# A change to a kernel

A Trainium2 kernel in raw Bass. Each change is traced through the code before it is run; then its result is given, and at the end why.

## The inputs

From the reference program:

~~~python
kernel_name = 'mk_flamingo_gated_d1_seqx_r8_662c69'
~~~

The reference program's inputs, by name, type and shape:

~~~text
x: float32 [16, 128, 256]
ctx_2048: float32 [16, 128, 256]
g_xattn: float32 [1]
g_ffn: float32 [1]
L0_xattn_Wq: float32 [256, 256]
L0_xattn_bq: float32 [256]
L0_xattn_Wkv: float32 [256, 512]
L0_xattn_bkv: float32 [512]
L0_xattn_Wp: float32 [256, 256]
L0_xattn_bp: float32 [256]
L0_ffn_router_w: float32 [32, 256]
L0_ffn_expert_bias: float32 [32]
L0_ffn_gate_w: float32 [32, 128, 256]
L0_ffn_up_w: float32 [32, 128, 256]
L0_ffn_down_w: float32 [32, 256, 128]
L0_ffn_shared_gate_w: float32 [128, 256]
L0_ffn_shared_up_w: float32 [128, 256]
L0_ffn_shared_down_w: float32 [256, 128]
~~~

## The kernel

This version passes the check below.

~~~python
from contextlib import ExitStack
import numpy as np
import concourse.bass as bass
from concourse import mybir
ALU = mybir.AluOpType
ACT = mybir.ActivationFunctionType
AX = mybir.AxisListType
F32 = mybir.dt.float32
BF16 = mybir.dt.bfloat16
F16 = mybir.dt.float16
U8 = mybir.dt.uint8
U16 = mybir.dt.uint16
P = 128
ROUND = 1.5 * 2.0 ** 23
OFFSET = 1024.0
class Stage:
    def __init__(self, sem, step=1):
        self.sem, self.step, self.count = sem, step, 0
    def mark(self, instruction):
        instruction.then_inc(self.sem, self.step)
        self.count += self.step
        return self.sem, self.count
class Engine:
    def __init__(self, eng):
        self.eng, self.seen = eng, {}
    def need(self, *steps):
        for step in steps:
            if step is None:
                continue
            sem, value = step
            if self.seen.get(id(sem), 0) < value:
                self.seen[id(sem)] = value
                self.eng.wait_ge(sem, value)
        return self.eng
def build(nc, io):
    T, D = io["x"].shape
    H, HD = 16, D // 16
    E, S4 = io["router_wT"].shape[1], 4
    I = io["gateT"].shape[2]
    NT, C = T // P, D // P
    PAIRS = H // 2
    NE = E + 1
    LN255 = float(np.log(np.float64(255.0)))
    with ExitStack() as ctx:
        scopes = [ctx]
        def sb(name, shape, dt=F32):
            return scopes[-1].enter_context(nc.sbuf_tensor(name, shape, dt))
        def open_scope():
            scopes.append(ExitStack())
        def close_scope():
            scopes.pop().close()
        def stage(name, step=1):
            return Stage(ctx.enter_context(nc.semaphore(name)), step)
        pe, dve, act, pool, sp = (Engine(e) for e in (nc.tensor, nc.vector, nc.scalar, nc.gpsimd, nc.sync))
        x_sb = sb("x_sb", [P, NT, D])
        xn = sb("xn", [P, NT, D])
        xT = sb("xT", [P, C, T])
        cT = sb("cT", [P, C, T])
        wq = sb("wq", [P, C, D])
        wkv = sb("wkv", [P, C, 2 * D])
        wp = sb("wp", [P, C, D])
        rows = sb("rows", [1, 3 * D + 2])
        bv = sb("bv", [P, C])
        wr = sb("wr", [P, C, E])
        eb = sb("eb", [1, E])
        ones = sb("ones", [1, P])
        ident = sb("ident", [P, P])
        ident_b = sb("ident_b", [P, P], BF16)
        ident_h = sb("ident_h", [P, P], F16)
        gates = sb("gates", [P, 2])
        less_offset = sb("less_offset", [P, 1])
        S_ps = ctx.enter_context(nc.psum_tensor("S_ps", [P, 3, 2, 512], F32))
        T_ps = ctx.enter_context(nc.psum_tensor("T_ps", [P, 1, 512], F32))
        O_ps = ctx.enter_context(nc.psum_tensor("O_ps", [P, 2, D], F32))
        ld_x = stage("ld_x", 16)
        ld_w = stage("ld_w", 16)
        ld_c = stage("ld_c", 16)
        ld_l = stage("ld_l", 16)
        got_x = ld_x.mark(nc.sync.dma_start(x_sb[:], io["x"].rearrange("(n p) d -> p n d", p=P)))
        for src, dst in ((io["wq"], wq), (io["wkv"], wkv)):
            got_w = ld_w.mark(nc.sync.dma_start(dst[:], src.rearrange("(c p) d -> p c d", p=P)))
        got_w = ld_w.mark(nc.sync.dma_start(rows[:], io["rows"]))
        got_w = ld_w.mark(nc.sync.dma_start(bv[:], io["bv"]))
        got_c = ld_c.mark(nc.scalar.dma_start(cT[:], io["ctxT"].rearrange("(c p) t -> p c t", p=P)))
        got_l = ld_l.mark(nc.scalar.dma_start(wp[:], io["wp"].rearrange("(c p) d -> p c d", p=P)))
        got_l = ld_l.mark(nc.scalar.dma_start(wr[:], io["router_wT"].rearrange("(c p) e -> p c e", p=P)))
        got_l = ld_l.mark(nc.scalar.dma_start(eb[:], io["expert_bias"]))
        consts = stage("consts")
        made = consts.mark(nc.gpsimd.memset(ident[:], 0.0))
        pool.need(made)
        made = consts.mark(nc.gpsimd.affine_select(out=ident[:], in_=ident[:], compare_op=ALU.not_equal, fill=1.0,
                                                   base=0, pattern=[[-1, P]], channel_multiplier=1))
        pool.need(made)
        consts.mark(nc.gpsimd.tensor_copy(ident_b[:], ident[:]))
        consts.mark(nc.gpsimd.tensor_copy(ident_h[:], ident[:]))
        consts.mark(nc.gpsimd.memset(less_offset[:], -OFFSET))
        got_const = consts.mark(nc.gpsimd.memset(ones[:], 1.0))
        chain = stage("chain")
        def then(instruction):
            dve.need(chain.mark(instruction))
        root_s = stage("root_s")
        def inverse_root(out, var, tmp, y, n):
            then(nc.vector.tensor_scalar(tmp, var, 1e-5, None, ALU.add))
            act.need((chain.sem, chain.count))
            got = root_s.mark(nc.scalar.activation(y, tmp, ACT.Sqrt))
            dve.need(got)
            then(nc.vector.reciprocal(out, y))
            then(nc.vector.tensor_tensor(out, out, tmp, ALU.mult))
            then(nc.vector.tensor_tensor(out, out, y, ALU.add))
            then(nc.vector.tensor_scalar(out, out, 0.5, None, ALU.mult))
            then(nc.vector.reciprocal(out, out))
        stats = sb("stats", [P, NT, 6])
        mv = sb("mv", [P, NT, 2])
        rstd = sb("rstd", [P, NT])
        root_t = sb("root_t", [P, NT])
        root_y = sb("root_y", [P, NT])
        normed = stage("normed")
        def layer_norm():
            for n in range(NT):
                ins = nc.vector.bn_stats(stats[:, n, :], x_sb[:, n, :])
            then(ins)
            for n in range(NT):
                ins = nc.vector.bn_aggr(mv[:, n, :], stats[:, n, :])
            then(ins)
            inverse_root(rstd[:], mv[:, :, 1], root_t[:], root_y[:], NT)
            steps = []
            for n in range(NT):
                steps.append(normed.mark(nc.vector.tensor_scalar(xn[:, n, :], x_sb[:, n, :], mv[:, n, 0:1],
                                                                 rstd[:, n:n + 1], ALU.subtract, ALU.mult)))
            return steps
        turned = stage("turned")
        turned_out = stage("turned_out")
        free = {}
        def bank(k):
            return S_ps[:, k // 2, k % 2, :]
        def turn(src, dst, ready):
            out = []
            for g in range(NT // 2):
                k = g % 2
                pe.need(got_const, ready[2 * g], ready[2 * g + 1], free.get(k))
                for c in range(C):
                    for n in range(2):
                        ins = nc.tensor.transpose(bank(k)[:, (2 * c + n) * P:(2 * c + n + 1) * P],
                                                  src[:, 2 * g + n, c * P:(c + 1) * P], ident[:])
                got = turned.mark(ins)
                act.need(got)
                step = turned_out.mark(nc.scalar.copy(dst[:, :, 2 * g * P:(2 * g + 2) * P],
                                                      bank(k).rearrange("p (c t) -> p c t", c=C)))
                free[k] = step
                out.append(step)
            return out
        dve.need(got_x)
        steps = layer_norm()
        xT_steps = turn(xn, xT, steps)
        open_scope()
        qT = sb("qT", [P, PAIRS, T], BF16)
        kT = sb("kT", [P, PAIRS, T], BF16)
        v_int = sb("v_int", [P, NT, D], BF16)
        sq = sb("sq", [P, NT, H])
        neg_sq = sb("neg_sq", [P, NT, H])
        open_scope()
        vT = sb("vT", [P, C, T])
        proj = stage("proj")
        q4 = sb("q4", [P, 2, 2, H, 4, HD], BF16)
        quant = sb("quant", [P, 2, H, HD])
        kfull = sb("kfull", [P, 2, H, HD])
        rest1 = sb("rest1", [P, 2, H, HD])
        amax = sb("amax", [P, 2, H])
        rec = sb("rec", [P, 2, H])
        sk = sb("sk", [P, 2, H])
        then(nc.vector.memset(q4[:], 0.0))
        ready4 = stage("ready4")
        turn4 = stage("turn4")
        out4 = stage("out4")
        buf4_free = [None, None]
        def heads(row, w, w0, src, src_steps, scale, dst, keep_scale, split, count):
            for g in range(NT // 2):
                k = 2 + g % 2
                b = g % 2
                pe.need(src_steps[g], got_w, got_const, free.get(k))
                for n in range(2):
                    o = bank(k)[:, n * D:(n + 1) * D]
                    for c in range(C):
                        nc.tensor.matmul(o, src[:, c, (2 * g + n) * P:(2 * g + n + 1) * P], w[:, c, w0:w0 + D],
                                         start=(c == 0), stop=False)
                    ins = nc.tensor.matmul(o, ones[:], rows[:, row * D:(row + 1) * D], start=False, stop=True)
                dve.need(proj.mark(ins))
                ps = bank(k).rearrange("p (n h d) -> p n h d", n=2, h=H)
                then(nc.vector.tensor_reduce(amax[:], ps, AX.X, ALU.max, apply_absolute_value=True))
                s = keep_scale[:, 2 * g:2 * g + 2, :] if keep_scale is not None else sk[:]
                then(nc.vector.tensor_scalar(s, amax[:], scale / 127.0, 1e-8, ALU.mult, ALU.max))
                then(nc.vector.reciprocal(rec[:], s))
                if scale != 1.0:
                    then(nc.vector.tensor_scalar(rec[:], rec[:], scale, None, ALU.mult))
                rb = rec[:].unsqueeze(3).broadcast_to([P, 2, H, HD])
                ins = nc.vector.tensor_tensor(quant[:], ps, rb, ALU.mult)
                then(ins)
                free[k] = (chain.sem, chain.count)
                then(nc.vector.tensor_scalar(quant[:], quant[:], 127.0, -127.0, ALU.min, ALU.max))
                dve.need(buf4_free[b])
                if not split:
                    for n in range(2):
                        ins = nc.vector.tensor_scalar(q4[:, b, n, :, 0:3, :],
                                                      quant[:, n].unsqueeze(2).broadcast_to([P, H, 3, HD]),
                                                      ROUND, ROUND, ALU.add, ALU.subtract)
                else:
                    then(nc.vector.tensor_scalar(quant[:], quant[:], ROUND, ROUND, ALU.add, ALU.subtract))
                    sb_ = sk[:].unsqueeze(3).broadcast_to([P, 2, H, HD])
                    then(nc.vector.tensor_tensor(kfull[:], quant[:], sb_, ALU.mult))
                    hi, mid, lo = (q4[:, b, :, :, j, :] for j in range(3))
                    then(nc.vector.tensor_copy(hi, kfull[:]))
                    then(nc.vector.tensor_tensor(rest1[:], kfull[:], hi, ALU.subtract))
                    then(nc.vector.tensor_copy(mid, rest1[:]))
                    ins = nc.vector.tensor_tensor(lo, rest1[:], mid, ALU.subtract)
                step = ready4.mark(ins)
                for n in range(2):
                    k2 = 4 + n
                    pe.need(step, free.get(k2))
                    tb = bank(k2).bitcast(BF16)
                    for pair in range(PAIRS):
                        ins = nc.tensor.transpose(tb[:, pair * P:(pair + 1) * P],
                                                  q4[:, b, n, 2 * pair:2 * pair + 2, :, :].rearrange("p h s d -> p (h s d)"),
                                                  ident_b[:])
                    act.need(turn4.mark(ins))
                    t0 = (2 * g + n) * P
                    free[k2] = out4.mark(nc.scalar.copy(dst[:, :, t0:t0 + P],
                                                        tb.rearrange("p (c t) -> p c t", c=PAIRS)))
                buf4_free[b] = (turn4.sem, turn4.count)
            return (out4.sem, out4.count)
        k_ready = heads(1, wkv, 0, cT, [got_c] * 8, 1.0, kT, None, True, 0)
        q_ready = heads(0, wq, 0, xT, xT_steps, 0.25, qT, sq, False, 1)
        then(nc.vector.tensor_scalar(neg_sq[:], sq[:], -1.0, None, ALU.mult))
        vproj = stage("vproj")
        vout = stage("vout")
        for c in range(C):
            for t in range(T // 512):
                k = t % 2
                pe.need(free.get(k))
                for d in range(C):
                    ins = nc.tensor.matmul(bank(k), wkv[:, d, D + c * P:D + (c + 1) * P],
                                           cT[:, d, t * 512:(t + 1) * 512], start=(d == 0), stop=(d == C - 1))
                act.need(vproj.mark(ins))
                free[k] = vout.mark(nc.scalar.activation(vT[:, c, t * 512:(t + 1) * 512], bank(k), ACT.Identity,
                                                         bias=bv[:, c:c + 1]))
        dve.need((vout.sem, vout.count))
        vmax = sb("vmax", [P, C])
        sv = sb("sv", [P, C])
        rv = sb("rv", [P, C])
        vTi = sb("vTi", [P, C, T], BF16)
        then(nc.vector.tensor_reduce(vmax[:], vT[:], AX.X, ALU.max, apply_absolute_value=True))
        then(nc.vector.tensor_scalar(sv[:], vmax[:], 1.0 / 127.0, 1e-8, ALU.mult, ALU.max))
        then(nc.vector.reciprocal(rv[:], sv[:]))
        for c in range(C):
            ins = nc.vector.tensor_scalar(vT[:, c, :], vT[:, c, :], rv[:, c:c + 1], 127.0, ALU.mult, ALU.min)
        then(ins)
        then(nc.vector.tensor_scalar(vT[:], vT[:], -127.0, ROUND, ALU.max, ALU.add))
        ins = nc.vector.tensor_scalar(vTi[:], vT[:], ROUND, None, ALU.subtract)
        v_round = ready4.mark(ins)
        dve.need(got_l)
        for c in range(C):
            ins = nc.vector.tensor_scalar(wp[:, c, :], wp[:, c, :], sv[:, c:c + 1], None, ALU.mult)
        then(ins)
        wp_scaled = (chain.sem, chain.count)
        for g in range(NT // 4):
            k = 2 + g % 2
            pe.need(v_round, free.get(k))
            tb = bank(k).bitcast(BF16)
            for n in range(4):
                for c in range(C):
                    ins = nc.tensor.transpose(tb[:, (2 * n + c) * P:(2 * n + c + 1) * P],
                                              vTi[:, c, (4 * g + n) * P:(4 * g + n + 1) * P], ident_b[:])
            act.need(turn4.mark(ins))
            free[k] = out4.mark(nc.scalar.copy(v_int[:, 4 * g:4 * g + 4, :], tb.rearrange("p (n d) -> p n d", n=4)))
        v_ready = (out4.sem, out4.count)
        close_scope()
        NB_E = 2
        words = sb("words", [P, NB_E, T], U16)
        pT = sb("pT", [P, 2, 2, T // 2], BF16)
        hmax = sb("hmax", [P, 4, 2])
        nbias = sb("nbias", [P, 4, 1])
        nb_t = sb("nb_t", [P, 4, 1])
        psums = sb("psums", [P, NT, H, 2])
        norm = sb("norm", [P, NT, H])
        pool.need(q_ready, k_ready, v_ready, wp_scaled)
        filled = consts.mark(nc.gpsimd.memset(words[:], 0x6400))
        heads_out = xn
        s_mm, s_max, s_bias, s_exp = stage("s_mm"), stage("s_max"), stage("s_bias"), stage("s_exp")
        s_turn, s_evac, s_pv, s_norm = stage("s_turn"), stage("s_evac"), stage("s_pv"), stage("s_norm")
        U = NT * H
        score, expd, turnd, evac, pvd, biasd = {}, {}, {}, {}, {}, {}
        normd = {}
        bytes_of = words[:].bitcast(U8).rearrange("p b (t two) -> p b t two", two=2)
        word_f16 = words[:].bitcast(F16)
        t_bank = T_ps[:, 0, :].bitcast(F16)
        def do_scores(u, half):
            t, h = divmod(u, H)
            j = 2 * u + half
            pe.need(k_ready, q_ready, expd.get(j - 3), free.get(2 * (j % 3)), free.get(2 * (j % 3) + 1))
            r = 64 * (h % 2)
            for m in range(2):
                k0 = (2 * half + m) * 512
                ins = nc.tensor.matmul(S_ps[:, j % 3, m, :], qT[r:r + 64, h // 2, t * P:(t + 1) * P],
                                       kT[r:r + 64, h // 2, k0:k0 + 512], start=True, stop=True)
            score[j] = s_mm.mark(ins)
        def do_max(u, half):
            j = 2 * u + half
            dve.need(score[j], biasd.get(u - 4))
            s_max.mark(nc.vector.tensor_reduce(hmax[:, u % 4, half:half + 1], S_ps[:, j % 3, :, :], AX.XY, ALU.max))
        def do_bias(u):
            t, h = divmod(u, H)
            dve.need((s_max.sem, s_max.count), expd.get(2 * (u - 4) + 1))
            then(nc.vector.scalar_tensor_tensor(out=nb_t[:, u % 4, :], in0=hmax[:, u % 4, 0:1],
                                                scalar=hmax[:, u % 4, 1:2], in1=neg_sq[:, t, h:h + 1],
                                                op0=ALU.max, op1=ALU.mult))
            biasd[u] = s_bias.mark(nc.vector.tensor_scalar(nbias[:, u % 4, :], nb_t[:, u % 4, :], LN255, None, ALU.add))
        def do_exp(u, half):
            t, h = divmod(u, H)
            j = 2 * u + half
            act.need(biasd[u], filled, turnd.get((u - NB_E, half)))
            expd[j] = s_exp.mark(nc.scalar.activation(
                bytes_of[:, u % NB_E, half * (T // 2):(half + 1) * (T // 2), 0:1],
                S_ps[:, j % 3, :, :].rearrange("p m (n o) -> p (m n) o", o=1), ACT.Exp,
                bias=nbias[:, u % 4, :], scale=sq[:, t, h:h + 1], accum_out=psums[:, t, h, half:half + 1]))
        def do_turn(u, half):
            pe.need(expd[2 * u + half], evac.get((u, 0)) if half else evac.get((u - 1, 1)))
            for m in range(NT // 2):
                k0 = (half * (NT // 2) + m) * P
                ins = nc.tensor.transpose(t_bank[:, m * P:(m + 1) * P], word_f16[:, u % NB_E, k0:k0 + P], ident_h[:])
            turnd[u, half] = s_turn.mark(ins)
        def do_evac(u, half):
            e = act if half == 0 else dve
            e.need(turnd[u, half], pvd.get((u - 2, half)))
            o = pT[:, u % 2, half, :]
            if half == 0:
                ins = nc.scalar.activation(o, t_bank, ACT.Identity, bias=less_offset[:])
            else:
                ins = nc.vector.tensor_scalar(o, t_bank, OFFSET, None, ALU.subtract)
            evac[u, half] = (s_evac if half else s_evac0).mark(ins)
        s_evac0 = stage("s_evac0")
        def do_pv(u, half):
            t, h = divmod(u, H)
            pe.need(evac[u, half], v_ready, normd.get(t - 1))
            for m in range(NT // 2):
                kt = half * (NT // 2) + m
                ins = nc.tensor.matmul(O_ps[:, t % 2, h * HD:(h + 1) * HD], pT[:, u % 2, half, m * P:(m + 1) * P],
                                       v_int[:, kt, h * HD:(h + 1) * HD], start=(kt == 0), stop=(kt == NT - 1))
            pvd[u, half] = s_pv.mark(ins)
        def do_norm(t):
            dve.need(pvd[t * H + H - 1, 1], expd[2 * (t * H + H - 1) + 1])
            n = norm[:, t, :]
            then(nc.vector.tensor_tensor(n, psums[:, t, :, 0], psums[:, t, :, 1], ALU.add))
            then(nc.vector.reciprocal(n, n))
            then(nc.vector.tensor_scalar(n, n, 1e-8, None, ALU.max))
            normd[t] = s_norm.mark(nc.vector.tensor_tensor(
                heads_out[:, t, :].rearrange("p (h d) -> p h d", h=H), O_ps[:, t % 2, :].rearrange("p (h d) -> p h d", h=H),
                n.unsqueeze(2).broadcast_to([P, H, HD]), ALU.mult))
        for i in range(U + 2):
            a, b = i - 1, i - 2
            if i < U:
                do_scores(i, 0)
            if 0 <= a < U:
                do_exp(a, 0)
            if i < U:
                do_max(i, 0)
            if b >= 0:
                do_turn(b, 1)
                do_evac(b, 1)
                do_pv(b, 0)
            if i < U:
                do_scores(i, 1)
                do_max(i, 1)
                do_bias(i)
            if 0 <= a < U:
                do_turn(a, 0)
                do_exp(a, 1)
                do_evac(a, 0)
            if b >= 0:
                do_pv(b, 1)
                if b % H == H - 1:
                    do_norm(b // H)
        close_scope()
        open_scope()
        for k in range(6):
            free[k] = expd[2 * U - 1]
        hT = cT
        hT_steps = turn(heads_out, hT, [normd[t] for t in range(NT)])
        s_gate = stage("s_gate")
        pe.need(expd[2 * U - 1], evac[U - 1, 1])
        ins = nc.tensor.matmul(T_ps[:, 0, 0:2], ones[:], rows[:, 3 * D:3 * D + 2], start=True, stop=True)
        act.need(s_gate.mark(ins))
        gate_step = s_gate.mark(nc.scalar.activation(gates[:], T_ps[:, 0, 0:2], ACT.Tanh))
        dve.need(gate_step)
        pe.need(wp_scaled)
        s_res = stage("s_res")
        for g in range(NT // 2):
            k = 2 + g % 2
            pe.need(hT_steps[g], free.get(k))
            for n in range(2):
                o = bank(k)[:, n * D:(n + 1) * D]
                for c in range(C):
                    nc.tensor.matmul(o, hT[:, c, (2 * g + n) * P:(2 * g + n + 1) * P], wp[:, c, :],
                                     start=(c == 0), stop=False)
                ins = nc.tensor.matmul(o, ones[:], rows[:, 2 * D:3 * D], start=False, stop=True)
            dve.need(proj.mark(ins))
            xo = x_sb[:, 2 * g:2 * g + 2, :].rearrange("p n d -> p (n d)")
            free[k] = s_res.mark(nc.vector.scalar_tensor_tensor(out=xo, in0=bank(k), scalar=gates[:, 0:1], in1=xo,
                                                                op0=ALU.mult, op1=ALU.add))
        dve.need((s_res.sem, s_res.count), (turned.sem, turned.count))
        steps = layer_norm()
        x2_steps = turn(xn, xT, steps)
        lg = sb("lg", [P, NT, E])
        sc = sb("sc", [P, NT, E])
        t1 = sb("t1", [P, NT, E])
        t2 = sb("t2", [P, NT, E])
        SENT = -3.0e38
        choose = sb("choose", [P, NT, E + 8])
        chosen = sb("chosen", [P, NT, E + 8])
        top = sb("top", [P, NT, 8])
        prob = sb("prob", [P, NT, NE])
        psum1 = sb("psum1", [P, NT])
        bank_lg = bank(4)
        s_lg = stage("s_lg")
        pe.need(got_l, free.get(4))
        for n in range(NT):
            pe.need(x2_steps[n // 2])
            for c in range(C):
                ins = nc.tensor.matmul(bank_lg[:, n * E:(n + 1) * E], xT[:, c, n * P:(n + 1) * P], wr[:, c, :],
                                       start=(c == 0), stop=(c == C - 1))
        lg_done = s_lg.mark(ins)
        pe.need(free.get(5))
        ins = nc.tensor.matmul(bank(5)[:, 0:E], ones[:], eb[:], start=True, stop=True)
        eb_done = s_lg.mark(ins)
        dve.need(eb_done)
        ps_lg = bank_lg.rearrange("p (n e) -> p n e", n=NT)
        then(nc.vector.tensor_copy(lg[:], ps_lg))
        then(nc.vector.tensor_scalar(t1[:], lg[:], -1.0, None, ALU.mult))
        then(nc.vector.tensor_tensor(t1[:], lg[:], t1[:], ALU.min))
        act.need((chain.sem, chain.count))
        s_rt = stage("s_rt")
        act.need(s_rt.mark(nc.scalar.activation(t2[:], t1[:], ACT.Exp)))
        got = s_rt.mark(nc.scalar.activation(t1[:], t2[:], ACT.Ln, bias=1.0))
        dve.need(got)
        then(nc.vector.scalar_tensor_tensor(out=t1[:], in0=lg[:], scalar=0.0, in1=t1[:], op0=ALU.max, op1=ALU.add))
        act.need((chain.sem, chain.count))
        got = s_rt.mark(nc.scalar.activation(t2[:], t1[:], ACT.Sqrt))
        dve.need(got)
        then(nc.vector.tensor_scalar(t2[:], t2[:], 1e-18, None, ALU.max))
        then(nc.vector.reciprocal(sc[:], t2[:]))
        then(nc.vector.tensor_tensor(sc[:], sc[:], t1[:], ALU.mult))
        then(nc.vector.tensor_tensor(sc[:], sc[:], t2[:], ALU.add))
        then(nc.vector.tensor_scalar(sc[:], sc[:], 0.5, None, ALU.mult))
        then(nc.vector.memset(choose[:], SENT))
        then(nc.vector.tensor_tensor(choose[:, :, 0:E], sc[:], bank(5)[:, 0:E].unsqueeze(1).broadcast_to([P, NT, E]),
                                     ALU.add))
        for n in range(NT):
            ins = nc.vector.max(top[:, n, :], choose[:, n, :])
        then(ins)
        then(nc.vector.memset(top[:, :, S4:8], SENT))
        for n in range(NT):
            ins = nc.vector.match_replace(chosen[:, n, :], top[:, n, :], choose[:, n, :], 2.0 * -1.5e38)
        then(ins)
        then(nc.vector.tensor_tensor(prob[:, :, 0:E], chosen[:, :, 0:E], choose[:, :, 0:E], ALU.not_equal))
        then(nc.vector.tensor_tensor(prob[:, :, 0:E], prob[:, :, 0:E], sc[:], ALU.mult))
        then(nc.vector.tensor_reduce(psum1[:], prob[:, :, 0:E], AX.X, ALU.add))
        then(nc.vector.tensor_scalar(psum1[:], psum1[:], 1e-20, None, ALU.add))
        then(nc.vector.reciprocal(psum1[:], psum1[:]))
        then(nc.vector.tensor_scalar(psum1[:], psum1[:], 0.5, None, ALU.mult))
        then(nc.vector.tensor_tensor(prob[:, :, 0:E], prob[:, :, 0:E],
                                     psum1[:].unsqueeze(2).broadcast_to([P, NT, E]), ALU.mult))
        then(nc.vector.memset(prob[:, :, E:NE], 0.5))
        probs_step = (chain.sem, chain.count)
        probT = sb("probT", [NE, T])
        s_pt = stage("s_pt")
        for g in range(4):
            k = g % 2
            pe.need(probs_step, free.get(k))
            for n in range(4):
                ins = nc.tensor.transpose(bank(k)[0:NE, n * P:(n + 1) * P], prob[:, 4 * g + n, :], ident[:])
            act.need(turned.mark(ins))
            free[k] = s_pt.mark(nc.scalar.copy(probT[:, 512 * g:512 * (g + 1)], bank(k)[0:NE, :]))
        sp.need((s_pt.sem, s_pt.count))
        st_p = stage("st_p", 16)
        probs_stored = st_p.mark(nc.sync.dma_start(io["prob_scratch"], probT[:]))
        TB = 1024
        NSUB = TB // 512
        NTB = TB // P
        WB = 3
        HB = 2
        wg_sb = sb("wg_sb", [P, WB, C, I])
        wu_sb = sb("wu_sb", [P, WB, C, I])
        wd_sb = sb("wd_sb", [P, WB, D])
        pb_sb = sb("pb_sb", [P, WB, TB])
        gc = sb("gc", [P, 2, 512])
        uc = sb("uc", [P, 2, 512])
        th = sb("th", [P, 2, 512])
        gp = sb("gp", [P, 2, 512])
        hid = sb("hid", [P, HB, TB])
        ld_e = [stage(f"ld_e{n}", 16) for n in range(WB)]
        s_gu, s_gc, s_uc, s_th, s_gp, s_st, s_hid, s_dn = (
            stage(n) for n in ("s_gu", "s_gc", "s_uc", "s_th", "s_gp", "s_st", "s_hid", "s_dn"))
        def out_tile(n):
            if n < 4:
                return bank(4 + n // 2)[:, (n % 2) * D:(n % 2 + 1) * D]
            if n < 6:
                return T_ps[:, 0, (n % 2) * D:(n % 2 + 1) * D]
            return O_ps[:, n % 2, :]
        result = [sb(f"result{n}", [P, D]) for n in range(NTB)]
        st_o = stage("st_o", 16)
        s_fin = stage("s_fin")
        sp.need(probs_stored)
        act.need(probs_stored)
        gu_ready, gc_d, uc_d, gp_d, hid_d, dn_d, th_d, st_d = {}, {}, {}, {}, {}, {}, {}, {}
        fin = []
        items = [(b, e) for b in range(T // TB) for e in range(NE)]
        def load(i):
            b, e = items[i]
            w = i % WB
            sp.need(dn_d.get(i - WB), gp_d.get((i - WB, NSUB - 1)))
            ld_e[w].mark(nc.sync.dma_start(wg_sb[:, w], io["gateT"][e].rearrange("(c p) i -> p c i", p=P)))
            ld_e[w].mark(nc.sync.dma_start(wu_sb[:, w], io["upT"][e].rearrange("(c p) i -> p c i", p=P)))
            ld_e[w].mark(nc.sync.dma_start(wd_sb[:, w], io["downT"][e]))
            return ld_e[w].mark(nc.sync.dma_start(pb_sb[:, w], io["prob_scratch"][e:e + 1, b * TB:(b + 1) * TB]
                                                  .broadcast_to([P, TB])))
        loaded = {i: load(i) for i in range(WB)}
        def gate_up(i, s):
            b, e = items[i]
            j = NSUB * i + s
            t0 = b * TB + s * 512
            pe.need(loaded[i], gc_d.get(j - 2), uc_d.get(j - 2), free.get(j % 2), free.get(2 + j % 2))
            for w, o in ((wg_sb, bank(j % 2)), (wu_sb, bank(2 + j % 2))):
                for c in range(C):
                    ins = nc.tensor.matmul(o, w[:, i % WB, c, :], xT[:, c, t0:t0 + 512], start=(c == 0), stop=(c == C - 1))
            gu_ready[j] = s_gu.mark(ins)
        def hidden(i, s):
            j = NSUB * i + s
            q = j % 2
            dve.need(gu_ready[j], gp_d.get((i - 1, s)) if NSUB == 2 else None, th_d.get(j - 2))
            gc_d[j] = s_gc.mark(nc.vector.tensor_scalar(gc[:, q, :], bank(q), 7.0, -7.0, ALU.min, ALU.max))
            uc_d[j] = s_uc.mark(nc.vector.tensor_scalar(uc[:, q, :], bank(2 + q), 7.0, -7.0, ALU.min, ALU.max))
            act.need(gc_d[j], st_d.get(j - 2))
            th_d[j] = s_th.mark(nc.scalar.activation(th[:, q, :], gc[:, q, :], ACT.Tanh, scale=0.5))
            pool.need(loaded[i], gc_d[j], st_d.get(j - 2))
            gp_d[i, s] = s_gp.mark(nc.gpsimd.tensor_tensor(gp[:, q, :], gc[:, q, :], pb_sb[:, i % WB, s * 512:(s + 1) * 512],
                                                           ALU.mult))
            dve.need(th_d[j], gp_d[i, s])
            st_d[j] = s_st.mark(nc.vector.scalar_tensor_tensor(out=gp[:, q, :], in0=th[:, q, :], scalar=1.0,
                                                               in1=gp[:, q, :], op0=ALU.add, op1=ALU.mult))
            dve.need(st_d[j], uc_d[j], dn_d.get(i - HB))
            hid_d[i, s] = s_hid.mark(nc.vector.tensor_tensor(hid[:, i % HB, s * 512:(s + 1) * 512], gp[:, q, :],
                                                             uc[:, q, :], ALU.mult))
        def down(i):
            b, e = items[i]
            if e == 0 and b > 0:
                pe.need(fin[-1])
            if i == 0:
                pe.need(*(free.get(k) for k in (4, 5)), gate_step, eb_done, probs_step, lg_done)
            for n in range(NTB):
                pe.need(hid_d[i, n * P // 512])
                ins = nc.tensor.matmul(out_tile(n), hid[:, i % HB, n * P:(n + 1) * P], wd_sb[:, i % WB, :],
                                       start=(e == 0 and n % 2 == 0), stop=(e == NE - 1), skip_group_check=True)
            dn_d[i] = s_dn.mark(ins)
        def finish(b):
            for n in range(NTB):
                r = result[n]
                t = b * NTB + n
                dve.need(dn_d[b * NE + NE - 1], (st_o.sem, 16 * NTB * b) if b else None)
                fin.append(s_fin.mark(nc.vector.scalar_tensor_tensor(out=r[:], in0=out_tile(n), scalar=gates[:, 1:2],
                                                                     in1=x_sb[:, t, :], op0=ALU.mult, op1=ALU.add)))
                act.need(fin[-1])
                st_o.mark(nc.scalar.dma_start(io["out"].rearrange("(n p) d -> n p d", p=P)[t], r[:]))
        for i in range(len(items) + 1):
            if i < len(items):
                for s in range(NSUB):
                    gate_up(i, s)
            if i > 0:
                down(i - 1)
                if i - 1 + WB < len(items):
                    loaded[i - 1 + WB] = load(i - 1 + WB)
            if i > 0 and items[i - 1][1] == NE - 1:
                finish(items[i - 1][0])
            if i < len(items):
                for s in range(NSUB):
                    hidden(i, s)
        sp.need((st_o.sem, st_o.count), probs_stored)
        act.need((st_o.sem, st_o.count))
        close_scope()
def kernel(x, ctx_2048, g_xattn, g_ffn, L0_xattn_Wq, L0_xattn_bq, L0_xattn_Wkv, L0_xattn_bkv, L0_xattn_Wp,
           L0_xattn_bp, L0_ffn_router_w, L0_ffn_expert_bias, L0_ffn_gate_w, L0_ffn_up_w, L0_ffn_down_w,
           L0_ffn_shared_gate_w, L0_ffn_shared_up_w, L0_ffn_shared_down_w):
    import concourse.bacc as bacc
    from concourse.bass_utils import run_bass_kernel_spmd as run
    n = np.asarray
    D = x.shape[-1]
    bkv = n(L0_xattn_bkv)
    arrays = {
        "x": n(x).reshape(-1, D),
        "ctxT": n(ctx_2048).reshape(-1, D).T,
        "wq": n(L0_xattn_Wq), "wkv": n(L0_xattn_Wkv), "wp": n(L0_xattn_Wp),
        "rows": np.concatenate([n(L0_xattn_bq), bkv[:D], n(L0_xattn_bp), n(g_xattn).reshape(1),
                                n(g_ffn).reshape(1)])[None, :],
        "bv": bkv[D:].reshape(-1, 128).T,
        "router_wT": n(L0_ffn_router_w).T,
        "expert_bias": n(L0_ffn_expert_bias)[None, :],
        "gateT": np.concatenate([n(L0_ffn_gate_w), n(L0_ffn_shared_gate_w)[None]]).transpose(0, 2, 1),
        "upT": np.concatenate([n(L0_ffn_up_w), n(L0_ffn_shared_up_w)[None]]).transpose(0, 2, 1),
        "downT": np.concatenate([n(L0_ffn_down_w), n(L0_ffn_shared_down_w)[None]]).transpose(0, 2, 1),
    }
    arrays = {k: np.ascontiguousarray(a) for k, a in arrays.items()}
    nc = bacc.Bacc("TRN2", target_bir_lowering=False, num_devices=1)
    io = {k: nc.dram_tensor(f"in_{k}", a.shape, mybir.dt.from_np(a.dtype), kind="ExternalInput").ap()
          for k, a in arrays.items()}
    T = arrays["x"].shape[0]
    io["out"] = nc.dram_tensor("out_y", (T, D), F32, kind="ExternalOutput").ap()
    io["prob_scratch"] = nc.dram_tensor("prob_scratch", (arrays["gateT"].shape[0], T), F32, kind="Internal").ap()
    build(nc, io)
    r = run(nc, [{f"in_{k}": a for k, a in arrays.items()}], core_ids=[0])
    return r.results[0]["out_y"].reshape(x.shape)
~~~

## The check

Each version is built for the chip and then run in the instruction-level simulator with its race detector on. The run must end, and the outputs must be finite and agree with the reference within bounds. A version can fail by a data race, a semaphore race, a deadlock, NaN or inf, wrong values, a read of memory that it has not written, or a refusal by the build. The simulator fills memory that was never written with NaN and refuses most reads of bytes that still belong to an earlier tile. The race detector takes semaphore waits and drains, with what follows from them, as order. Queue order serves between TensorE's matmuls and transposes, except in the row-tile case below; on another engine it does not order a compute instruction's write after an earlier compute instruction's read, whatever the distance. It also counts as data races, when nothing orders them, two engines on one PSUM bank and 32-partition quadrant, reads included; two matmuls from different row tiles of one tiling mode into one bank and quadrant; and two Pool instructions in which different Q7 cores both read or both write the same 16 partitions, the cores being counted from each operand's start partition. A wait on an engine's compute instruction covers its earlier compute instructions. Most reads of SBUF or PSUM bytes last written under another tensor's name are refused, padding included.

## Change 1, to the kernel above

~~~diff
--- before.py
+++ after.py
@@ -54,8 +54,6 @@
         pe, dve, act, pool, sp = (Engine(e) for e in (nc.tensor, nc.vector, nc.scalar, nc.gpsimd, nc.sync))
         x_sb = sb("x_sb", [P, NT, D])
         xn = sb("xn", [P, NT, D])
-        xT = sb("xT", [P, C, T])
-        cT = sb("cT", [P, C, T])
         wq = sb("wq", [P, C, D])
         wkv = sb("wkv", [P, C, 2 * D])
         wp = sb("wp", [P, C, D])
@@ -68,10 +66,19 @@
         ident_b = sb("ident_b", [P, P], BF16)
         ident_h = sb("ident_h", [P, P], F16)
         gates = sb("gates", [P, 2])
-        less_offset = sb("less_offset", [P, 1])
-        S_ps = ctx.enter_context(nc.psum_tensor("S_ps", [P, 3, 2, 512], F32))
-        T_ps = ctx.enter_context(nc.psum_tensor("T_ps", [P, 1, 512], F32))
-        O_ps = ctx.enter_context(nc.psum_tensor("O_ps", [P, 2, D], F32))
+        banks = ctx.enter_context(nc.psum_tensor("banks", [P, 8, 512], F32))
+        open_scope()
+        qT = sb("qT", [P, H, T], BF16)
+        kT = sb("kT", [P, PAIRS, T], BF16)
+        v_int = sb("v_int", [P, NT, D], BF16)
+        v_corr = sb("v_corr", [P, NT // 2, D], F16)
+        minus_offset = sb("minus_offset", [P, P], F16)
+        sq = sb("sq", [P, NT, H])
+        neg_sq = sb("neg_sq", [P, NT, H])
+        open_scope()
+        xT = sb("xT", [P, C, T])
+        cT = sb("cT", [P, C, T])
+        vT = xn[:].rearrange("p n d -> p (n d)").rearrange("p (c t) -> p c t", c=C)
         ld_x = stage("ld_x", 16)
         ld_w = stage("ld_w", 16)
         ld_c = stage("ld_c", 16)
@@ -93,8 +100,10 @@
         pool.need(made)
         consts.mark(nc.gpsimd.tensor_copy(ident_b[:], ident[:]))
         consts.mark(nc.gpsimd.tensor_copy(ident_h[:], ident[:]))
-        consts.mark(nc.gpsimd.memset(less_offset[:], -OFFSET))
         got_const = consts.mark(nc.gpsimd.memset(ones[:], 1.0))
+        zeroed = consts.mark(nc.gpsimd.memset(qT[:], 0.0))
+        consts.mark(nc.gpsimd.memset(v_corr[:], 0.0))
+        consts_all = consts.mark(nc.gpsimd.memset(minus_offset[:], -OFFSET))
         chain = stage("chain")
         def then(instruction):
             dve.need(chain.mark(instruction))
@@ -132,7 +141,7 @@
         turned_out = stage("turned_out")
         free = {}
         def bank(k):
-            return S_ps[:, k // 2, k % 2, :]
+            return banks[:, k, :]
         def turn(src, dst, ready):
             out = []
             for g in range(NT // 2):
@@ -152,14 +161,6 @@
         dve.need(got_x)
         steps = layer_norm()
         xT_steps = turn(xn, xT, steps)
-        open_scope()
-        qT = sb("qT", [P, PAIRS, T], BF16)
-        kT = sb("kT", [P, PAIRS, T], BF16)
-        v_int = sb("v_int", [P, NT, D], BF16)
-        sq = sb("sq", [P, NT, H])
-        neg_sq = sb("neg_sq", [P, NT, H])
-        open_scope()
-        vT = sb("vT", [P, C, T])
         proj = stage("proj")
         q4 = sb("q4", [P, 2, 2, H, 4, HD], BF16)
         quant = sb("quant", [P, 2, H, HD])
@@ -223,8 +224,13 @@
                                                   ident_b[:])
                     act.need(turn4.mark(ins))
                     t0 = (2 * g + n) * P
-                    free[k2] = out4.mark(nc.scalar.copy(dst[:, :, t0:t0 + P],
-                                                        tb.rearrange("p (c t) -> p c t", c=PAIRS)))
+                    tb = tb.rearrange("p (c t) -> p c t", c=PAIRS)
+                    if split:
+                        free[k2] = out4.mark(nc.scalar.copy(dst[:, :, t0:t0 + P], tb))
+                    else:
+                        act.need(zeroed)
+                        nc.scalar.copy(dst[0:64, 0:H:2, t0:t0 + P], tb[0:64])
+                        free[k2] = out4.mark(nc.scalar.copy(dst[64:P, 1:H:2, t0:t0 + P], tb[64:P]))
                 buf4_free[b] = (turn4.sem, turn4.count)
             return (out4.sem, out4.count)
         k_ready = heads(1, wkv, 0, cT, [got_c] * 8, 1.0, kT, None, True, 0)
@@ -239,22 +245,22 @@
                 for d in range(C):
                     ins = nc.tensor.matmul(bank(k), wkv[:, d, D + c * P:D + (c + 1) * P],
                                            cT[:, d, t * 512:(t + 1) * 512], start=(d == 0), stop=(d == C - 1))
-                act.need(vproj.mark(ins))
+                act.need(vproj.mark(ins), (turned.sem, turned.count))
                 free[k] = vout.mark(nc.scalar.activation(vT[:, c, t * 512:(t + 1) * 512], bank(k), ACT.Identity,
                                                          bias=bv[:, c:c + 1]))
         dve.need((vout.sem, vout.count))
         vmax = sb("vmax", [P, C])
         sv = sb("sv", [P, C])
         rv = sb("rv", [P, C])
-        vTi = sb("vTi", [P, C, T], BF16)
-        then(nc.vector.tensor_reduce(vmax[:], vT[:], AX.X, ALU.max, apply_absolute_value=True))
+        vTi = xT[:].bitcast(BF16)[:, :, 0:T]
+        then(nc.vector.tensor_reduce(vmax[:], vT, AX.X, ALU.max, apply_absolute_value=True))
         then(nc.vector.tensor_scalar(sv[:], vmax[:], 1.0 / 127.0, 1e-8, ALU.mult, ALU.max))
         then(nc.vector.reciprocal(rv[:], sv[:]))
         for c in range(C):
             ins = nc.vector.tensor_scalar(vT[:, c, :], vT[:, c, :], rv[:, c:c + 1], 127.0, ALU.mult, ALU.min)
         then(ins)
-        then(nc.vector.tensor_scalar(vT[:], vT[:], -127.0, ROUND, ALU.max, ALU.add))
-        ins = nc.vector.tensor_scalar(vTi[:], vT[:], ROUND, None, ALU.subtract)
+        then(nc.vector.tensor_scalar(vT, vT, -127.0, ROUND, ALU.max, ALU.add))
+        ins = nc.vector.tensor_scalar(vTi, vT, ROUND, None, ALU.subtract)
         v_round = ready4.mark(ins)
         dve.need(got_l)
         for c in range(C):
@@ -272,123 +278,137 @@
             act.need(turn4.mark(ins))
             free[k] = out4.mark(nc.scalar.copy(v_int[:, 4 * g:4 * g + 4, :], tb.rearrange("p (n d) -> p n d", n=4)))
         v_ready = (out4.sem, out4.count)
+        ones_b = sb("ones_b", [P, 2], BF16)
+        vs_hi = sb("vs_hi", [2, 512], F16)
+        vs_lo = sb("vs_lo", [2, 512])
+        then(nc.vector.memset(ones_b[:], 1.0))
+        dve.need(got_const, consts_all)
+        pe.need((chain.sem, chain.count), v_ready)
+        for g in range(NT // 4):
+            k = 2 + g % 2
+            pe.need(free.get(k))
+            for n in range(4):
+                ins = nc.tensor.matmul(bank(k)[0:2, (n // 2) * D:(n // 2 + 1) * D], ones_b[:], v_int[:, 4 * g + n, :],
+                                       start=(n % 2 == 0), stop=(n % 2 == 1))
+            dve.need(turn4.mark(ins))
+            sums = bank(k)[0:2, :]
+            then(nc.vector.tensor_copy(vs_hi[:], sums))
+            then(nc.vector.tensor_tensor(vs_lo[:], sums, vs_hi[:], ALU.subtract))
+            free[k] = (chain.sem, chain.count)
+            then(nc.vector.tensor_scalar(vs_lo[:], vs_lo[:], ident[0:2, 1:2], None, ALU.mult))
+            then(nc.vector.scalar_tensor_tensor(out=v_corr[0:2, 2 * g:2 * g + 2, :].rearrange("p n d -> p (n d)"),
+                                                in0=vs_hi[:], scalar=ident[0:2, 0:1], in1=vs_lo[:],
+                                                op0=ALU.mult, op1=ALU.add))
+        v_ready2 = (chain.sem, chain.count)
         close_scope()
-        NB_E = 2
-        words = sb("words", [P, NB_E, T], U16)
-        pT = sb("pT", [P, 2, 2, T // 2], BF16)
-        hmax = sb("hmax", [P, 4, 2])
-        nbias = sb("nbias", [P, 4, 1])
-        nb_t = sb("nb_t", [P, 4, 1])
+        NB = 4
+        words = sb("words", [P, NB, T], U16)
+        pT = sb("pT", [P, NB, NT, P], F16)
+        MR = 8
+        hmax = sb("hmax", [P, MR, 4])
+        htwo = sb("htwo", [P, MR, 2])
+        nb_t = sb("nb_t", [P, MR, 1])
+        nbias = sb("nbias", [P, MR, 1])
         psums = sb("psums", [P, NT, H, 2])
         norm = sb("norm", [P, NT, H])
-        pool.need(q_ready, k_ready, v_ready, wp_scaled)
+        pool.need(q_ready, k_ready, v_ready, wp_scaled, v_ready2)
         filled = consts.mark(nc.gpsimd.memset(words[:], 0x6400))
         heads_out = xn
-        s_mm, s_max, s_bias, s_exp = stage("s_mm"), stage("s_max"), stage("s_bias"), stage("s_exp")
-        s_turn, s_evac, s_pv, s_norm = stage("s_turn"), stage("s_evac"), stage("s_pv"), stage("s_norm")
+        s_mm, s_max, s_two, s_neg, s_bias, s_exp = (stage(n) for n in ("s_mm", "s_max", "s_two", "s_neg", "s_bias", "s_exp"))
+        s_sc, s_pv, s_norm = stage("s_sc"), stage("s_pv"), stage("s_norm")
+        s_turn = [stage(f"s_turn{n}", 16) for n in range(NB)]
         U = NT * H
-        score, expd, turnd, evac, pvd, biasd = {}, {}, {}, {}, {}, {}
-        normd = {}
+        scored, maxd, scored2, expd, turnd, pvd, biasd, normd = ({} for _ in range(8))
         bytes_of = words[:].bitcast(U8).rearrange("p b (t two) -> p b t two", two=2)
         word_f16 = words[:].bitcast(F16)
-        t_bank = T_ps[:, 0, :].bitcast(F16)
-        def do_scores(u, half):
+        def score(out, u, k0):
             t, h = divmod(u, H)
-            j = 2 * u + half
-            pe.need(k_ready, q_ready, expd.get(j - 3), free.get(2 * (j % 3)), free.get(2 * (j % 3) + 1))
-            r = 64 * (h % 2)
-            for m in range(2):
-                k0 = (2 * half + m) * 512
-                ins = nc.tensor.matmul(S_ps[:, j % 3, m, :], qT[r:r + 64, h // 2, t * P:(t + 1) * P],
-                                       kT[r:r + 64, h // 2, k0:k0 + 512], start=True, stop=True)
-            score[j] = s_mm.mark(ins)
-        def do_max(u, half):
-            j = 2 * u + half
-            dve.need(score[j], biasd.get(u - 4))
-            s_max.mark(nc.vector.tensor_reduce(hmax[:, u % 4, half:half + 1], S_ps[:, j % 3, :, :], AX.XY, ALU.max))
+            return nc.tensor.matmul(out, qT[:, h, t * P:(t + 1) * P], kT[:, h // 2, k0:k0 + 512], start=True, stop=True)
+        def do_scores_max(u, m):
+            j = 4 * u + m
+            pe.need(k_ready, q_ready, maxd.get(j - 3), free.get(j % 3))
+            scored[j] = s_mm.mark(score(bank(j % 3), u, m * 512))
+        def do_max(u, m):
+            j = 4 * u + m
+            dve.need(scored[j], biasd.get(u - MR))
+            maxd[j] = s_max.mark(nc.vector.tensor_reduce(hmax[:, u % MR, m:m + 1], bank(j % 3), AX.X, ALU.max))
         def do_bias(u):
             t, h = divmod(u, H)
-            dve.need((s_max.sem, s_max.count), expd.get(2 * (u - 4) + 1))
-            then(nc.vector.scalar_tensor_tensor(out=nb_t[:, u % 4, :], in0=hmax[:, u % 4, 0:1],
-                                                scalar=hmax[:, u % 4, 1:2], in1=neg_sq[:, t, h:h + 1],
-                                                op0=ALU.max, op1=ALU.mult))
-            biasd[u] = s_bias.mark(nc.vector.tensor_scalar(nbias[:, u % 4, :], nb_t[:, u % 4, :], LN255, None, ALU.add))
+            r = u % MR
+            pool.need(maxd[4 * u + 3], expd.get(2 * (u - MR) + 1), q_ready)
+            pool.need(s_two.mark(nc.gpsimd.tensor_scalar(htwo[:, r, :], hmax[:, r, 0:2], hmax[:, r, 2:3],
+                                                         hmax[:, r, 3:4], ALU.max, ALU.max)))
+            pool.need(s_neg.mark(nc.gpsimd.tensor_scalar(nb_t[:, r, :], htwo[:, r, 0:1], htwo[:, r, 1:2],
+                                                         neg_sq[:, t, h:h + 1], ALU.max, ALU.mult)))
+            biasd[u] = s_bias.mark(nc.gpsimd.tensor_scalar(nbias[:, r, :], nb_t[:, r, :], LN255, None, ALU.add))
+        def do_scores_exp(u, half):
+            j = 2 * u + half
+            pe.need(expd.get(j - 2), free.get(3 + 2 * (j % 2)), free.get(4 + 2 * (j % 2)))
+            for m in range(2):
+                ins = score(bank(3 + 2 * (j % 2) + m), u, (2 * half + m) * 512)
+            scored2[j] = s_sc.mark(ins)
         def do_exp(u, half):
             t, h = divmod(u, H)
             j = 2 * u + half
-            act.need(biasd[u], filled, turnd.get((u - NB_E, half)))
+            b0 = 3 + 2 * (j % 2)
+            act.need(scored2[j], biasd[u], filled, turnd.get(u - NB))
             expd[j] = s_exp.mark(nc.scalar.activation(
-                bytes_of[:, u % NB_E, half * (T // 2):(half + 1) * (T // 2), 0:1],
-                S_ps[:, j % 3, :, :].rearrange("p m (n o) -> p (m n) o", o=1), ACT.Exp,
-                bias=nbias[:, u % 4, :], scale=sq[:, t, h:h + 1], accum_out=psums[:, t, h, half:half + 1]))
-        def do_turn(u, half):
-            pe.need(expd[2 * u + half], evac.get((u, 0)) if half else evac.get((u - 1, 1)))
-            for m in range(NT // 2):
-                k0 = (half * (NT // 2) + m) * P
-                ins = nc.tensor.transpose(t_bank[:, m * P:(m + 1) * P], word_f16[:, u % NB_E, k0:k0 + P], ident_h[:])
-            turnd[u, half] = s_turn.mark(ins)
-        def do_evac(u, half):
-            e = act if half == 0 else dve
-            e.need(turnd[u, half], pvd.get((u - 2, half)))
-            o = pT[:, u % 2, half, :]
-            if half == 0:
-                ins = nc.scalar.activation(o, t_bank, ACT.Identity, bias=less_offset[:])
-            else:
-                ins = nc.vector.tensor_scalar(o, t_bank, OFFSET, None, ALU.subtract)
-            evac[u, half] = (s_evac if half else s_evac0).mark(ins)
-        s_evac0 = stage("s_evac0")
-        def do_pv(u, half):
+                bytes_of[:, u % NB, half * (T // 2):(half + 1) * (T // 2), 0:1],
+                banks[:, b0:b0 + 2, :].rearrange("p m (n o) -> p (m n) o", o=1), ACT.Exp,
+                bias=nbias[:, u % MR, :], scale=sq[:, t, h:h + 1], accum_out=psums[:, t, h, half:half + 1]))
+        def do_turn(u):
+            sp.need(expd[2 * u + 1], pvd.get(u - NB))
+            turnd[u] = s_turn[u % NB].mark(nc.sync.dma_start_transpose(pT[:, u % NB, :, :], word_f16[:, u % NB, :]))
+        def do_pv(u):
             t, h = divmod(u, H)
-            pe.need(evac[u, half], v_ready, normd.get(t - 1))
-            for m in range(NT // 2):
-                kt = half * (NT // 2) + m
-                ins = nc.tensor.matmul(O_ps[:, t % 2, h * HD:(h + 1) * HD], pT[:, u % 2, half, m * P:(m + 1) * P],
-                                       v_int[:, kt, h * HD:(h + 1) * HD], start=(kt == 0), stop=(kt == NT - 1))
-            pvd[u, half] = s_pv.mark(ins)
+            cols = slice(h * HD, (h + 1) * HD)
+            pe.need(turnd[u], v_ready, v_ready2, normd.get(t - 1))
+            for kt in range(NT):
+                ins = nc.tensor.matmul(bank(7)[:, cols], pT[:, u % NB, kt, :], v_int[:, kt, cols],
+                                       start=(kt == 0), stop=(kt == NT - 1))
+                if kt % 2 == 0:
+                    nc.tensor.matmul(bank(7)[:, cols], minus_offset[:], v_corr[:, kt // 2, cols], start=False, stop=False)
+            pvd[u] = s_pv.mark(ins)
         def do_norm(t):
-            dve.need(pvd[t * H + H - 1, 1], expd[2 * (t * H + H - 1) + 1])
+            dve.need(pvd[t * H + H - 1], expd[2 * (t * H + H - 1) + 1])
             n = norm[:, t, :]
             then(nc.vector.tensor_tensor(n, psums[:, t, :, 0], psums[:, t, :, 1], ALU.add))
             then(nc.vector.reciprocal(n, n))
             then(nc.vector.tensor_scalar(n, n, 1e-8, None, ALU.max))
             normd[t] = s_norm.mark(nc.vector.tensor_tensor(
-                heads_out[:, t, :].rearrange("p (h d) -> p h d", h=H), O_ps[:, t % 2, :].rearrange("p (h d) -> p h d", h=H),
+                heads_out[:, t, :].rearrange("p (h d) -> p h d", h=H), bank(7)[:, 0:D].rearrange("p (h d) -> p h d", h=H),
                 n.unsqueeze(2).broadcast_to([P, H, HD]), ALU.mult))
-        for i in range(U + 2):
-            a, b = i - 1, i - 2
+        LAG_X, LAG_V = 2, 5
+        for i in range(U + LAG_V):
+            a, v = i - LAG_X, i - LAG_V
+            for half in range(2):
+                if i < U:
+                    for m in range(2 * half, 2 * half + 2):
+                        do_scores_max(i, m)
+                        do_max(i, m)
+                if 0 <= a < U:
+                    do_scores_exp(a, half)
+                    do_exp(a, half)
             if i < U:
-                do_scores(i, 0)
-            if 0 <= a < U:
-                do_exp(a, 0)
-            if i < U:
-                do_max(i, 0)
-            if b >= 0:
-                do_turn(b, 1)
-                do_evac(b, 1)
-                do_pv(b, 0)
-            if i < U:
-                do_scores(i, 1)
-                do_max(i, 1)
                 do_bias(i)
             if 0 <= a < U:
-                do_turn(a, 0)
-                do_exp(a, 1)
-                do_evac(a, 0)
-            if b >= 0:
-                do_pv(b, 1)
-                if b % H == H - 1:
-                    do_norm(b // H)
+                do_turn(a)
+            if v >= 0:
+                do_pv(v)
+                if v % H == H - 1:
+                    do_norm(v // H)
         close_scope()
         open_scope()
-        for k in range(6):
+        for k in range(7):
             free[k] = expd[2 * U - 1]
-        hT = cT
+        hT = sb("hT", [P, C, T])
+        xT = sb("x2T", [P, C, T])
         hT_steps = turn(heads_out, hT, [normd[t] for t in range(NT)])
         s_gate = stage("s_gate")
-        pe.need(expd[2 * U - 1], evac[U - 1, 1])
-        ins = nc.tensor.matmul(T_ps[:, 0, 0:2], ones[:], rows[:, 3 * D:3 * D + 2], start=True, stop=True)
+        pe.need(expd[2 * U - 1])
+        ins = nc.tensor.matmul(bank(6)[:, 0:2], ones[:], rows[:, 3 * D:3 * D + 2], start=True, stop=True)
         act.need(s_gate.mark(ins))
-        gate_step = s_gate.mark(nc.scalar.activation(gates[:], T_ps[:, 0, 0:2], ACT.Tanh))
+        gate_step = s_gate.mark(nc.scalar.activation(gates[:], bank(6)[:, 0:2], ACT.Tanh))
         dve.need(gate_step)
         pe.need(wp_scaled)
         s_res = stage("s_res")
@@ -499,11 +519,7 @@
         s_gu, s_gc, s_uc, s_th, s_gp, s_st, s_hid, s_dn = (
             stage(n) for n in ("s_gu", "s_gc", "s_uc", "s_th", "s_gp", "s_st", "s_hid", "s_dn"))
         def out_tile(n):
-            if n < 4:
-                return bank(4 + n // 2)[:, (n % 2) * D:(n % 2 + 1) * D]
-            if n < 6:
-                return T_ps[:, 0, (n % 2) * D:(n % 2 + 1) * D]
-            return O_ps[:, n % 2, :]
+            return bank(4 + n // 2)[:, (n % 2) * D:(n % 2 + 1) * D]
         result = [sb(f"result{n}", [P, D]) for n in range(NTB)]
         st_o = stage("st_o", 16)
         s_fin = stage("s_fin")
~~~

### Trace

1. Hunks in order:
- `xT` and `cT` leave the base scope. One PSUM tensor `banks` of 8 banks replaces three.
- Two scopes open early, holding `qT` [P,16,T], `kT`, `v_int`, `v_corr`, `minus_offset`, then `xT` and `cT`. `vT` becomes a view of `xn`.
- Pool memsets of `qT`, `v_corr` and `minus_offset` are added.
- The q evacuation is split into two partition halves.
- The `vT` write gains a wait on `turned`. `vTi` becomes a view of `xT`.
- A new v-sum block fills `v_corr`.
- Attention is rewritten: max banks 0-2, exp banks 3-6, PV bank 7, bias on Pool, and a DMA transpose with four semaphores.
- The tail gets new `hT`, `x2T`, gate bank 6 and `out_tile` on banks 4-7.

2. Space. T=2048, D=256, C=2, NT=16. Base: `x_sb`+`xn` 32768, weights 8192, `rows` 3080, the rest about 1800, so about 45856. Outer scope: 65536+32768+8192+4096+256+2048 = 112896, sum 158752. Inner: `xT`+`cT` 32768, stats group 704, `q4` 8192, three 2048 buffers 6144, scales 384+96, `ones_b` 32, `vs_hi` 1024, `vs_lo` 2048 = 51392. The total is 210144 against about 208 KiB (the Trainium skill's SBUF page). It fits with about 2,700 to spare. E up to 32 adds under 200.

3. `stats = sb("stats"...)`, `mv`, `rstd`, `root_t` and `root_y` now land in the inner scope, because `open_scope()` moved above them, yet the second `layer_norm()` uses them after both scopes close. Is their memory live elsewhere? They start 112896+32768 = 145664 bytes above the base end. The tail scope holds `hT`+`x2T` 32768, router about 5-15K, `probT` 8192, weights about 9K (I=128), `pb_sb` 12288, four 4096 buffers, `hid` 8192, results 8192: roughly 100-110K, below 145664. No live overlap.

4. In attention the same bytes held `hmax`, `htwo`, `nb_t`, `nbias` and the head of `psums`. Would a read find another name? `bn_stats` writes all six columns before `bn_aggr` reads, `mv` is fully written, and `root_t`, `root_y` and `rstd` are written first. DVE's last `do_norm` waited on `expd[511]`, which follows the Pool bias steps. Writes are ordered and names renewed. The printed lines show no builder rule against a closed handle, so some risk remains.

5. `vT` over `xn`: PE transposes read `xn`. `act.need(..., (turned.sem, turned.count))` waits for all eight groups. `vTi` over `xT`: the q projections read `xT`, and DVE waited each `proj.mark`. The bitcast keeps the tensor's name and takes the first 2T of each 4-byte row pair's half-words; its layout is consistent for writer and reader.

6. `qT`: pair transposes put the even head on partitions 0-63 and the odd head on 64-127. The copies go to `dst[0:64, 0:H:2]` and `dst[64:P, 1:H:2]`, each 8 heads. The other half stays zero from the memset, with `act.need(zeroed)` before. `kT[:, h//2]` contracts all 128 rows, the foreign 64 meeting zeros. The first copy is unmarked, but the second's mark on ACT covers it.

7. v-sums: n=0,1 sum `v_int` tiles 4g, 4g+1 into columns 0-255; n=2,3 into 256-511. |sum| ≤ 256·127 = 32512, within fp16; `vs_lo` holds the remainder of at most 8, exact. `ident[0:2,1:2]` is (0,1), `ident[0:2,0:1]` is (1,0): row 0 gets hi, row 1 lo. `minus_offset` times these gives -1024·sum per pair, added at each even kt, eight times. That cancels the 1024 in every 0x64xx word. Last group matmul is kt=15 with stop. Running sums may pass 2^24 only in extreme cases, with unit-size rounding. `v_corr` rows 2-127 are Pool zeros; DVE waited `consts_all`, PE waits `v_ready2`.

8. Operand kinds: PV mixes fp16 stationary with bf16 moving. Neither is fp32, and the Trainium skill does not say the two must match. Pool `tensor_scalar` uses only SBUF fp32 operands with pointer scalars. Each DVE op has at most one PSUM input.

9. Max loop, u=0: j=0,1,2 in banks 0,1,2, j=3 waits `maxd[0]`. u=8 rewrites `hmax` slot 0 after `biasd[0]`. Pool forms max(h0,h2,h3) and max(h1,h2,h3), then their max times `neg_sq`; `neg_sq` came from DVE before `v_ready2`, which Pool awaited. `nb_t` and `nbias` reuse waits `expd[2(u-8)+1]`, itself behind `biasd[u-8]`. Closed.

10. Exp loop: j even uses banks 3,4, odd 5,6, each waiting `expd[j-2]`. ACT waits `turnd[u-4]` before rewriting `words`. SP waits `expd[2u+1]` and `pvd[u-4]`. One semaphore per slot: slot 0 goes 16, 32 at u=4, and the second increment follows `pvd[0]`, so no mixing. All transposes issue from SP, a single stream. Destination [128,16,128] from [128,2048], 2 bytes, partition multiple of 16, to SBUF: legal; out[k,kt,q] is what PV indexes.

11. Is there a cycle? At i=20: exp(18) needs turn(14), which needs pv(10), issued at i=15. pv(15) needs turn(15), issued at i=17. pv(16) needs `normd[0]`, issued at i=20 after pv(15). At the tail, i=U+4 runs only pv(U-1) and the norm. No wait points forward.

12. Aliases: `words` lies over `xT`, `pT` over `cT`. Pool's memset waits `v_ready`, `v_ready2`, so `vTi` readers are done. The `pT` DMA follows exp, which follows `filled`. The `hmax` group and `psums` lie over stats and `q4`, whose readers precede `out4`.

13. Tail: `free[0..6] = expd[2U-1]` also covers DVE's max reads, since that exp waited the bias. Bank 7's last reader is `normd[15]`, awaited by the turn. `down(0)` waits `gate_step` for bank 6 and `probs_step` for 4 and 5. `hT` over old `qT` is written after PE's later transposes.

14. No fault emerges. The riskiest accesses are the closed-scope `stats` group, closed by the tail scope ending well below its offset and by full rewrites before reads, and the SBUF transpose, closed by `sp.need(expd[2 * u + 1], pvd.get(u - NB))`. The forecast is a pass.

Verdict before the run: it passes the check (chance of passing: 75 in 100).

### Result

The version passed the check.

## Why change 1 passed

A near version failed with a data race:

~~~text
RaceCondition: Single-core race (core 0)
WRITE(pT) without proper synchronization with prior op READ(pT) which is PE instruction #489, but this WRITE is only synchronized with PE instructions through #488. The current op is SDMA packets on HWDGE queue of SP (qSPDynamicHW) engines 0,1,2,3,4,5,6,7,8,9,10,11,12,13,14,15 (#8 on engine 0).
Prior Instruction I-1370 :  PE Matmult wait:S[chain]>=161 out=[dt.float32@banks_set+3584:[[4096, 128], [1, 16]]] in=[dt.bfloat16@v_int_set:[[4096, 128], [1, 16]], dt.float16@pT_set:[[6144, 128], [1, 128]]] start_tensor_calc=True stop_tensor_calc=False tile_size=(128, 128) tile_position=(0, 0) 
[cut]
~~~

From that version to this one:

~~~diff
--- before.py
+++ after.py
@@ -302,5 +302,5 @@
         v_ready2 = (chain.sem, chain.count)
         close_scope()
-        NB = 3
+        NB = 4
         words = sb("words", [P, NB, T], U16)
         pT = sb("pT", [P, NB, NT, P], F16)
~~~

The easiest place to break is the reuse of a `pT` slot. `do_turn(u)` writes slot `u % NB` after `sp.need(expd[2 * u + 1], pvd.get(u - NB))`. `pvd` is filled while the program is emitted, `.get` yields `None` for an entry not yet made, and `need` skips `None`.

In pass i the loop issues `do_turn(i - 2)` before `do_pv(i - 5)`. With `NB = 3`, the turn looks up `pvd.get(i - 5)`, which is made only later in the same pass. The wait silently disappears on every reuse, and only `expd` is left as order. With `NB = 4` it looks up `pvd[i - 6]`, made one pass earlier, so the wait is real.

The near run's message fits: an SP transpose writes `pT` with no order after the read by PE matmul #489, as PE is covered only through #488. The matmul's output is at `banks_set+3584`, which is 7·512, so bank 7, head 0. With `start_tensor_calc=True` and the wait on `chain`, it is likely the first matmul of `do_pv(0)`, and the writer likely `do_turn(3)`.

The deciding rule is in the code: `NB` must exceed `LAG_V - LAG_X` = 3, given that the turn is issued first. That the access needs order at all comes from the message.

On a chip. No chip run of this version is shown, and a pass in the simulator leaves that open.

The trace in hindsight. The forecast was right. Steps 10 and 11 decided it: slot 0 is rewritten at u=4 behind `pvd[0]`, and turn(14), issued at i=16, needs pv(10), issued at i=15. They did not say that a missing entry drops the wait, nor that the margin is a single pass.

Step 5 is false in "takes the first 2T of each 4-byte row pair's half-words": `[:, :, 0:T]` takes the first T of 2T half-words per c, which is 2T bytes. Step 8 is loose in "with pointer scalars": the third Pool `tensor_scalar`, which writes `nbias`, takes the immediate `LN255`.

The result settles the doubt of step 4 over names taken in a closed scope, the mixed dtypes of step 8 and the transpose's legality in step 10, for this build and simulator. Step 3 took I=128 and a range for the router buffers.

To carry over. When a wait is looked up with `.get` in a table filled during emission, check for each buffer depth and pipeline lag that the entry already exists when the lookup runs; here a depth equal to the lag difference removed the wait without any error while the program was emitted.
